# A change to a kernel

A Trainium2 kernel in Tile for eight cores. Each change is traced through the code before it is run; then its result is given, and at the end why.

## The inputs

From the reference program:

~~~python
kernel_name = 'mk_seq_postln_d1_jaxref_r4_b77ff8'
~~~

The reference program's inputs, by name, type and shape, before any split over the cores:

~~~text
L0_attn_x: bfloat16 [4, 1024, 256]
L0_attn_W_in: bfloat16 [256, 1160]
L0_attn_conv_w: bfloat16 [640, 4]
L0_attn_conv_b: bfloat16 [640]
L0_attn_dt_bias: bfloat16 [8]
L0_attn_A_log: bfloat16 [8]
L0_attn_D: bfloat16 [8]
L0_attn_norm_w: bfloat16 [512]
L0_attn_W_out: bfloat16 [512, 256]
L0_ffn_sg: bfloat16 [704, 256]
L0_ffn_su: bfloat16 [704, 256]
L0_ffn_sd: bfloat16 [256, 704]
L0_ffn_rg: bfloat16 [7, 704, 256]
L0_ffn_ru: bfloat16 [7, 704, 256]
L0_ffn_rd: bfloat16 [7, 256, 704]
L0_ffn_wr: bfloat16 [7, 256]
L0_ffn_rb: bfloat16 [7]
~~~

## The kernel

This version passes the check below. Lines that stand in the diff are not repeated here, as marked.

~~~python
import contextlib
# ... lines 2 to 7 stand in the diff
U32 = mybir.dt.uint32
ACT = mybir.ActivationFunctionType
ALU = mybir.AluOpType
GROUPS = [list(range(8))]
def input_shard_spec():
    return {}
def kernel(tc, ins, outs):
    nc = tc.nc
# ... lines 16 to 30 stand in the diff
            G.tensor_scalar(out=t[:], in0=src, scalar1=eps, scalar2=None, op0=ALU.add)
            G.tensor_tensor(out=dst[:], in0=t[:], in1=mhalf[:], op=ALU.pow)
        pid_sp = SP.partition_id()
        cw = cp.tile([128, 5, 4], BF, name="cw")
        SP.dma_start(out=cw[:], in_=ins["L0_attn_conv_w"][:, :].rearrange("(t p) k -> p t k", p=128))
        xt = bp.tile([128, 4, 256], BF, name="xt")
        SP.dma_start(out=xt[:], in_=x_d[bass.ds(pid_sp * 512, 512), :].rearrange("(c p) d -> p c d", p=128))
        W = bp.tile([128, 2, 1160], BF, name="W")
        SP.dma_start(out=W[:], in_=ins["L0_attn_W_in"][:, :].rearrange("(k p) n -> p k n", p=128))
        hal = cp.tile([128, 256], BF, name="hal")
        V.memset(hal[:], 0.0)
        hb = (pid_sp // 2) * 1024 + (pid_sp % 2) * 509
        SP.dma_start(out=hal[0:3, :], in_=x_d[bass.ds(hb, 3), :])
        pidi = cp.tile([128, 1], U32, name="pidi")
        S.dma_start(out=pidi[:], in_=nc.partition_id_tensor[:, :].partition_broadcast(128))
        alog = cp.tile([128, 8], BF, name="alog")
        S.dma_start(out=alog[:], in_=ins["L0_attn_A_log"][:].partition_broadcast(128))
        dtb8 = cp.tile([128, 8], BF, name="dtb8")
# ... lines 49 to 55 stand in the diff
        V.memset(cbr[:], 0.0)
        SP.dma_start(out=cbr[0:1, :], in_=ins["L0_attn_conv_b"][:].unsqueeze(0))
# ... lines 58 to 67 stand in the diff
        es = pid_sp % 7
        es_g = G.partition_id() % 7
        for nm, rt, sh in (("g", "L0_ffn_rg", "L0_ffn_sg"), ("u", "L0_ffn_ru", "L0_ffn_su")):
            a = eflat[:, noff:noff + 1536].rearrange("p (t h) -> p t h", t=6)
            b = eflat[:, noff + 1536:noff + 3072].rearrange("p (t h) -> p t h", t=6)
            noff += 3072
            ra = ins[rt][bass.ds(es, 1), :, :].squeeze(0)
            SP.dma_start(out=a[:, 0:5, :], in_=ra[0:640, :].rearrange("(t p) h -> p t h", p=128))
            G.dma_start(out=a[0:64, 5, :], in_=ins[rt][bass.ds(es_g, 1), :, :].squeeze(0)[640:704, :])
            rs_ = ins[sh]
            SP.dma_start(out=b[:, 0:5, :], in_=rs_[0:640, :].rearrange("(t p) h -> p t h", p=128))
            G.dma_start(out=b[0:64, 5, :], in_=rs_[640:704, :])
            own[nm] = (a, b)
        da = eflat[:, noff:noff + 1536].rearrange("p (k i) -> p k i", k=2)
        db = eflat[:, noff + 1536:noff + 3072].rearrange("p (k i) -> p k i", k=2)
        SP.dma_start(out=da[:, :, 0:704], in_=ins["L0_ffn_rd"][bass.ds(es, 1), :, :].squeeze(0).rearrange("(k p) i -> p k i", p=128))
# ... lines 84 to 98 stand in the diff
        G.affine_select(out=e127[:], in_=e127[:], pattern=[[0, 128]], base=-127, channel_multiplier=1, compare_op=ALU.is_equal, fill=0.0)
        maskt = cp.tile([128, 4, 128], BF, name="maskt")
        G.memset(maskt[:], 0.0)
        G.affine_select(out=maskt[:], in_=maskt[:], pattern=[[0, 4], [1, 128]], base=0, channel_multiplier=-1, compare_op=ALU.is_ge, fill=-1e38)
        hio3 = cp.tile([128, 8, 128], BF, name="hio")
        hio = hio3[:]
        G.iota(hio, pattern=[[1, 8], [0, 128]], base=0, channel_multiplier=0, allow_small_or_imprecise_dtypes=True)
        pio = cp.tile([128, 1], I32, name="pio")
        G.iota(pio[:], pattern=[[0, 1]], base=0, channel_multiplier=1)
        pb = cp.tile([128, 4], I32, name="pb")
        V.tensor_scalar(out=pb[:, 0:1], in0=pio[:], scalar1=7, scalar2=None, op0=ALU.bitwise_and)
        V.tensor_scalar(out=pb[:, 1:2], in0=pio[:], scalar1=3, scalar2=3, op0=ALU.arith_shift_right, op1=ALU.bitwise_and)
        V.tensor_scalar(out=pb[:, 2:3], in0=pio[:], scalar1=5, scalar2=None, op0=ALU.arith_shift_right)
        V.tensor_scalar(out=pb[:, 3:4], in0=pidi[:].bitcast(I32), scalar1=1, scalar2=None, op0=ALU.bitwise_and)
        pf = cp.tile([128, 4], F32, name="pf")
        V.tensor_copy(out=pf[:], in_=pb[:])
        pidf = cp.tile([128, 1], F32, name="pidf")
        V.tensor_copy(out=pidf[:], in_=pidi[:].bitcast(I32))
        rm = cp.tile([128, 4], F32, name="rm")
        chm = cp.tile([128, 4], F32, name="chm")
        for r in range(4):
            V.tensor_scalar(out=rm[:, r:r + 1], in0=pf[:, 1:2], scalar1=float(r), scalar2=None, op0=ALU.is_equal)
            V.tensor_scalar(out=chm[:, r:r + 1], in0=pf[:, 2:3], scalar1=float(r), scalar2=None, op0=ALU.is_equal)
        mE = cp.tile([128, 1], F32, name="mE")
        V.tensor_add(out=mE[:], in0=rm[:, 0:1], in1=rm[:, 2:3])
        mO = cp.tile([128, 1], F32, name="mO")
        V.tensor_add(out=mO[:], in0=rm[:, 1:2], in1=rm[:, 3:4])
        m01 = cp.tile([128, 1], F32, name="m01")
        V.tensor_add(out=m01[:], in0=rm[:, 0:1], in1=rm[:, 1:2])
        m23 = cp.tile([128, 1], F32, name="m23")
        V.tensor_scalar(out=m23[:], in0=m01[:], scalar1=-1.0, scalar2=1.0, op0=ALU.mult, op1=ALU.add)
        nm23 = cp.tile([128, 1], F32, name="nm23")
        V.tensor_scalar(out=nm23[:], in0=m23[:], scalar1=-1.0, scalar2=None, op0=ALU.mult)
        delta = cp.tile([128, 8, 128], BF, name="delta")
        V.tensor_scalar(out=delta[:], in0=hio, scalar1=pf[:, 0:1], scalar2=None, op0=ALU.is_equal)
        d8 = cp.tile([128, 8], F32, name="d8")
        V.tensor_copy(out=d8[:].unsqueeze(2), in_=delta[:, :, 0:1])
        t8 = cp.tile([128, 8], F32, name="t8")
        dtb = cp.tile([128, 1], F32, name="dtb")
        V.tensor_tensor(out=t8[:], in0=d8[:], in1=dtb8[:], op=ALU.mult)
        V.reduce_sum(out=dtb[:], in_=t8[:], axis=mybir.AxisListType.X)
        t8b = cp.tile([128, 8], F32, name="t8b")
        alg = cp.tile([128, 1], F32, name="alg")
        V.tensor_tensor(out=t8b[:], in0=d8[:], in1=alog[:], op=ALU.mult)
        V.reduce_sum(out=alg[:], in_=t8b[:], axis=mybir.AxisListType.X)
        eA = cp.tile([128, 1], F32, name="eA")
        S.preload_act_table_set("natural_log_exp_and_others")
        S.activation(out=eA[:], in_=alg[:], func=ACT.Exp)
        negA = cp.tile([128, 1], F32, name="negA")
        V.tensor_scalar(out=negA[:], in0=eA[:], scalar1=-1.0, scalar2=None, op0=ALU.mult)
        D8f = cp.tile([128, 8], F32, name="D8f")
        V.tensor_copy(out=D8f[:], in_=D8[:])
        dd_ = cp.tile([128, 8, 128], BF, name="ddiag")
        for h in range(8):
            V.tensor_scalar(out=dd_[:, h, :], in0=idb[:], scalar1=D8f[:, h:h + 1], scalar2=None, op0=ALU.mult)
        is7 = cp.tile([128, 1], F32, name="is7")
        V.tensor_scalar(out=is7[:], in0=pidf[:], scalar1=7.0, scalar2=None, op0=ALU.is_equal)
        n7 = cp.tile([128, 1], F32, name="n7")
        V.tensor_scalar(out=n7[:], in0=is7[:], scalar1=-1.0, scalar2=1.0, op0=ALU.mult, op1=ALU.add)
        idA = cp.tile([128, 128], BF, name="idA")
# ... lines 159 to 164 stand in the diff
        for k in range(4):
            for t in range(4):
                T.matmul(cps[k][:, t * 128:(t + 1) * 128], lhsT=cw[:, t, k:k + 1].to_broadcast([128, 128]), rhs=idb[:], start=True, stop=True)
            S.activation(out=cwb[:, k, 0:512], in_=cps[k][:], func=ACT.Copy)
        c4 = mm_ps(name="cw4")
        for k in range(4):
            T.matmul(c4[:, k * 128:(k + 1) * 128], lhsT=cw[:, 4, k:k + 1].to_broadcast([128, 128]), rhs=idb[:], start=True, stop=True)
        S.activation(out=cwb[:, :, 512:640], in_=c4[:].rearrange("p (k c) -> p k c", k=4), func=ACT.Copy)
        Wk = pre[:, 0:5120].rearrange("p (t k c) -> p t k c", t=2, k=4)
        for kt in range(2):
            for k in range(4):
                V.tensor_tensor(out=Wk[:, kt, k, :], in0=W[:, kt, 512:1152], in1=cwb[:, k, :], op=ALU.mult)
        Wdt = cp.tile([128, 2, 4, 8], BF, name="Wdt")
        for kt in range(2):
            V.tensor_copy(out=Wdt[:, kt], in_=W[:, kt, 1152:1160].unsqueeze(1).to_broadcast([128, 4, 8]))
        xT = bp.tile([128, 2, 516], BF, name="xT")
        hm = cp.tile([128, 256], BF, name="hm")
        V.tensor_scalar(out=hm[:], in0=hal[:], scalar1=pf[:, 3:4], scalar2=None, op0=ALU.mult)
        for kt in range(2):
            ps = tp_ps(name="xtp")
            for c in range(4):
                T.transpose(ps[:, c * 128:(c + 1) * 128], xt[:, c, kt * 128:(kt + 1) * 128], idb[:])
            V.tensor_copy(out=xT[:, kt, 3:515], in_=ps[:])
            ph = tp_ps(shape=(128, 128), name="htp")
            T.transpose(ph[:], hm[:, kt * 128:(kt + 1) * 128], idb[:])
            V.tensor_copy(out=xT[:, kt, 0:3], in_=ph[:, 0:3])
        pdt = mm_ps(shape=(128, 128), name="pdt")
        for c in range(4):
            for kt in range(2):
                T.matmul(pdt[32 * c:32 * c + 32, :], lhsT=Wdt[:, kt].rearrange("p r h -> p (r h)"), rhs=xT[:, kt, 3 + 128 * c:131 + 128 * c], start=(kt == 0), stop=(kt == 1))
        def ct(name, dt=F32):
            return cp.tile([128, 128], dt, name=name)
        av = ct("av")
        S.activation(out=av[:], in_=pdt[:], func=ACT.Abs, bias=dtb[:])
        vp = ct("vp")
        V.tensor_scalar(out=vp[:], in0=pdt[:], scalar1=dtb[:], scalar2=0.0, op0=ALU.add, op1=ALU.max)
        ee = ct("ee")
        S.activation(out=ee[:], in_=av[:], func=ACT.Exp, scale=-1.0)
        lnw = ct("lnw")
        S.activation(out=lnw[:], in_=ee[:], func=ACT.Ln, bias=1.0)
        dm = ct("dm")
        V.tensor_scalar(out=dm[:], in0=ee[:], scalar1=1.0, scalar2=-1.0, op0=ALU.add, op1=ALU.add)
        mk = ct("mk")
        V.tensor_scalar(out=mk[:], in0=dm[:], scalar1=0.0, scalar2=None, op0=ALU.is_equal)
        V.tensor_add(out=dm[:], in0=dm[:], in1=mk[:])
        rec = ct("rec")
        V.reciprocal(out=rec[:], in_=dm[:])
        V.tensor_mul(out=rec[:], in0=rec[:], in1=lnw[:])
        V.tensor_add(out=rec[:], in0=rec[:], in1=mk[:])
        V.tensor_mul(out=rec[:], in0=rec[:], in1=ee[:])
        dt = ct("dt")
        V.tensor_add(out=dt[:], in0=rec[:], in1=vp[:])
        aa = ct("aa")
        V.tensor_scalar(out=aa[:], in0=dt[:], scalar1=negA[:], scalar2=None, op0=ALU.mult)
        zero = ct("zero")
        V.memset(zero[:], 0.0)
        cum = ct("cum")
        V.tensor_tensor_scan(out=cum[:], data0=aa[:], data1=zero[:], initial=0.0, op0=ALU.add, op1=ALU.min)
        hi = ct("hi", BF)
        V.tensor_copy(out=hi[:], in_=cum[:])
        lo = ct("lo", BF)
        V.tensor_tensor(out=lo[:], in0=cum[:], in1=hi[:], op=ALU.subtract)
        pc = ct("pc", BF)
        V.tensor_scalar(out=pc[:], in0=hi[:], scalar1=mE[:], scalar2=None, op0=ALU.mult)
        V.scalar_tensor_tensor(out=pc[:], in0=lo[:], scalar=mO[:], in1=pc[:], op0=ALU.mult, op1=ALU.add)
        lh = ct("lh", BF)
        V.tensor_scalar(out=lh[:], in0=pc[:], scalar1=nm23[:], scalar2=m01[:], op0=ALU.mult, op1=ALU.add)
        vr = ct("vr", BF)
        V.tensor_scalar(out=vr[:], in0=pc[:], scalar1=m01[:], scalar2=m23[:], op0=ALU.mult, op1=ALU.add)
        lhc = cp.tile([128, 4, 128], BF, name="lhc")
        for c in range(4):
            V.tensor_scalar(out=lhc[:, c, :], in0=lh[:], scalar1=chm[:, c:c + 1], scalar2=None, op0=ALU.mult)
        rhD = cp.tile([128, 8, 128], BF, name="rhD")
        V.tensor_tensor(out=rhD[:], in0=delta[:], in1=vr[:].unsqueeze(1).to_broadcast([128, 8, 128]), op=ALU.mult)
        ec = ct("ec")
        S.activation(out=ec[:], in_=cum[:], func=ACT.Exp)
        dec = ct("dec")
        S.activation(out=dec[:], in_=cum[:], func=ACT.Exp, scale=-1.0, bias=cum[:, 127:128])
        V.tensor_mul(out=dec[:], in0=dec[:], in1=dt[:])
        t4 = ct("t4")
        V.tensor_scalar(out=t4[:], in0=ec[:], scalar1=rm[:, 0:1], scalar2=None, op0=ALU.mult)
        V.scalar_tensor_tensor(out=t4[:], in0=dt[:], scalar=rm[:, 1:2], in1=t4[:], op0=ALU.mult, op1=ALU.add)
        V.scalar_tensor_tensor(out=t4[:], in0=dec[:], scalar=rm[:, 2:3], in1=t4[:], op0=ALU.mult, op1=ALU.add)
        ptm = mm_ps(shape=(128, 128), name="ptm")
        T.transpose(ptm[:], t4[:], idf[:])
        tm = cp.tile([128, 4, 4, 8], F32, name="tm")
        V.tensor_copy(out=tm[:].rearrange("p c r h -> p (c r h)"), in_=ptm[:])
        pcd = mm_ps(shape=(128, 32), name="pcd")
        T.matmul(pcd[:].rearrange("p (c h) -> p c h", c=4), lhsT=e127[:], rhs=tm[:, :, 0, :], start=True, stop=True)
        cd = cp.tile([128, 4, 4], F32, name="cd")
        pcd3 = pcd[:].rearrange("p (c h) -> p c h", c=4)
        V.tensor_copy(out=cd[0:64], in_=pcd3[0:64, :, 0:4])
        V.tensor_copy(out=cd[64:128], in_=pcd3[64:128, :, 4:8])
        cpd = cp.tile([128, 4, 4], F32, name="cpd")
# ... lines 259 to 266 stand in the diff
            np_ = 128
            for (a, b, n) in blocks:
                kk, mp = a.shape[0], a.shape[1]
                np_ = min(np_, mp)
                T.matmul(ps[0:mp, off:off + n], lhsT=a, rhs=idA[0:kk, 0:n], start=True, stop=False)
                T.matmul(ps[0:mp, off:off + n], lhsT=b, rhs=idB[0:kk, 0:n], start=False, stop=True)
                off += n
            S.activation(out=dst, in_=ps[0:np_, 0:off], func=ACT.Copy)
        for kt in range(2):
            hs = slice(kt * 128, kt * 128 + 128)
            ga, gb = own["g"]
            ua, ub = own["u"]
            for j in (0, 2):
                wtrans(mgu[:, kt, 2 * j:2 * j + 4, :].rearrange("p a b -> p (a b)"),
                       [(ga[:, j, hs], gb[:, j, hs], 128), (ua[:, j, hs], ub[:, j, hs], 128),
                        (ga[:, j + 1, hs], gb[:, j + 1, hs], 128), (ua[:, j + 1, hs], ub[:, j + 1, hs], 128)])
            wtrans(mgu[:, kt, 8:11, :].rearrange("p a b -> p (a b)"),
                   [(ga[:, 4, hs], gb[:, 4, hs], 128), (ua[:, 4, hs], ub[:, 4, hs], 128),
                    (ga[0:64, 5, hs], gb[0:64, 5, hs], 64), (ua[0:64, 5, hs], ub[0:64, 5, hs], 64)])
        for j in (0, 2):
            wtrans(mdn[:, j:j + 2, :].rearrange("p a b -> p (a b)"),
                   [(da[:, k, i * 128:(i + 1) * 128], db[:, k, i * 128:(i + 1) * 128], 128) for i in (j, j + 1) for k in (0, 1)])
        wtrans(mdn[:, 4, :], [(da[:, k, 512:640], db[:, k, 512:640], 128) for k in (0, 1)])
        wtrans(mdn[0:64, 5, :], [(da[:, k, 640:704], db[:, k, 640:704], 128) for k in (0, 1)])
        hbuf = bp.tile([128, 256], BF, name="hbuf")
        G.memset(mdn[64:128, 5, :], 0.0)
        cc = stack.enter_context(tc.collective(replica_groups=GROUPS, shared_outs=[egu[:], edn[:], hall[:], oall[:]], sems=7))
        sg_, sd_, sh_, so_ = cc.sems[0], cc.sems[1], cc.sems[2], cc.sems[3:7]
        n0 = cc.remote_dma_broadcast_einops(egu[:], mgu[:].rearrange("p k a b -> p (k a b)"), remote_sem=sg_, repeat="R p f -> S p R f")
        n1 = cc.remote_dma_broadcast_einops(edn[:], mdn[:].rearrange("p a b -> p (a b)"), remote_sem=sd_, repeat="R p f -> S p R f")
        Ls = []
        for c in range(4):
            pd = d_ps()
            for hh in range(2):
                sl = slice(hh * 512, hh * 512 + 512)
                T.matmul(pd[:, sl], lhsT=lhc[:, c, :], rhs=rhD[:, 4 * hh:4 * hh + 4, :].rearrange("p a b -> p (a b)"), start=True, stop=False)
                T.matmul(pd[:, sl], lhsT=idb[:], rhs=maskt[:].rearrange("p a b -> p (a b)"), start=False, stop=True)
            L = bp.tile([128, 8, 128], BF, name=f"L{c}")
            lastL = S.activation(out=L[:].rearrange("p a b -> p (a b)"), in_=pd[:], func=ACT.Exp)
            Ls.append(L)
        zs = na[:, 0:2048].rearrange("p (c n) -> p c n", c=4)
        xs = na[:, 2048:4096].rearrange("p (c n) -> p c n", c=4)
        bcs = na[:, 4096:4608].rearrange("p (c n) -> p c n", c=4)
        bT = bp.tile([64, 4, 128], BF, name="bT")
        cT = na[:, 4608:5120].rearrange("p (c n) -> p c n", c=4)
        xdt = bp.tile([128, 4, 512], BF, name="xdt")
        xw = bp.tile([128, 4, 512], BF, name="xw")
        hl = na[:, 5120:7168].bitcast(F32).rearrange("p (c n) -> p c n", c=4)
        for c in range(4):
            pbc = mm_ps(shape=(128, 128), name="pbc")
            T.matmul(pbc[:], lhsT=onesb[:], rhs=cbr[:, 512:640], start=True, stop=False)
            px = mm_ps(name="px")
            T.matmul(px[:], lhsT=onesb[:], rhs=cbr[:, 0:512], start=True, stop=False)
            for k in range(4):
                for kt in range(2):
                    l = xT[:, kt, 128 * c + k:128 * c + k + 128]
                    last = (k == 3 and kt == 1)
                    T.matmul(px[:], lhsT=l, rhs=Wk[:, kt, k, 0:512], start=False, stop=last)
                    T.matmul(pbc[:], lhsT=l, rhs=Wk[:, kt, k, 512:640], start=False, stop=last)
            with tc.issue_after(lastL.ins):
                S.activation(out=bcs[:, c, :], in_=pbc[:], func=ACT.Silu)
                S.activation(out=xs[:, c, :], in_=px[:], func=ACT.Silu)
            pz = mm_ps(name="pz")
            for kt in range(2):
                T.matmul(pz[:], lhsT=xT[:, kt, 3 + 128 * c:131 + 128 * c], rhs=W[:, kt, 0:512], start=(kt == 0), stop=(kt == 1))
            with tc.issue_after(lastL.ins):
                S.activation(out=zs[:, c, :], in_=pz[:], func=ACT.Silu)
            pb_ = tp_ps(shape=(128, 128), name="bctp")
            T.transpose(pb_[:], bcs[:, c, :], idb[:])
            V.tensor_copy(out=bT[:, c, :], in_=pb_[0:64, :])
            V.tensor_copy(out=cT[0:64, c, :], in_=pb_[64:128, :])
            V.tensor_copy(out=cT[64:128, c, :], in_=pb_[64:128, :])
            x3 = xs[:, c, :].rearrange("p (h d) -> p h d", h=8)
            G.tensor_tensor(out=xw[:, c, :].rearrange("p (h d) -> p h d", h=8), in0=x3, in1=tm[:, c, 2, :].unsqueeze(2).to_broadcast([128, 8, 64]), op=ALU.mult)
            G.tensor_tensor(out=xdt[:, c, :].rearrange("p (h d) -> p h d", h=8), in0=x3, in1=tm[:, c, 1, :].unsqueeze(2).to_broadcast([128, 8, 64]), op=ALU.mult)
            pst = mm_ps(shape=(128, 256), name="pst")
            T.matmul(pst[0:64, :], lhsT=bcs[:, c, 0:64], rhs=xw[:, c, 0:256], start=True, stop=True)
            T.matmul(pst[64:128, :], lhsT=bcs[:, c, 0:64], rhs=xw[:, c, 256:512], start=True, stop=True)
            if c == 0:
                V.tensor_copy(out=hl[:, 1, :], in_=pst[:])
            else:
                hv = wp.tile([128, 256], F32, name="hv")
                V.tensor_tensor(out=hv[:].rearrange("p (h d) -> p h d", h=4), in0=hl[:, c, :].rearrange("p (h d) -> p h d", h=4), in1=cd[:, c, :].unsqueeze(2).to_broadcast([128, 4, 64]), op=ALU.mult)
                V.tensor_tensor(out=(hl[:, c + 1, :] if c < 3 else hbuf[:]), in0=hv[:], in1=pst[:], op=ALU.add)
        n2 = cc.remote_dma_broadcast_einops(hall[:], hbuf[:], remote_sem=sh_, repeat="R p f -> S p R f")
        cc.wait_inc(sh_, n2, acquire=[hall[:]])
        pys = []
        for c in range(4):
            pg = tp_ps(shape=(128, 128), dt=F32, name="pg")
            T.matmul(pg[:], lhsT=bT[:, c, :], rhs=cT[0:64, c, :], start=True, stop=True)
            gs = wp.tile([128, 128], BF, name="gs")
            V.tensor_copy(out=gs[:], in_=pg[:])
            M = Ls[c]
            V.tensor_tensor(out=M[:], in0=M[:], in1=gs[:].unsqueeze(1).to_broadcast([128, 8, 128]), op=ALU.mult)
            py = mm_ps(name=f"py{c}")
            for h in range(8):
                hsl = slice(h * 64, h * 64 + 64)
                T.matmul(py[:, hsl], lhsT=dd_[:, h, :], rhs=xs[:, c, hsl], start=(h == 0), stop=False, skip_group_check=True)
            for h in range(8):
                hsl = slice(h * 64, h * 64 + 64)
                T.matmul(py[:, hsl], lhsT=M[:, h, :], rhs=xdt[:, c, hsl], start=False, stop=False, skip_group_check=True)
            pys.append(py)
        pid_v = V.partition_id()
        hcs = na[:, 7168:8192].rearrange("p (c n) -> p c n", c=4)
        V.tensor_scalar(out=hcs[:, 0, :], in0=hall[:, bass.ds((pid_v // 2) * 2, 1), :].squeeze(1), scalar1=pf[:, 3:4], scalar2=None, op0=ALU.mult)
        for c in range(1, 4):
            hv2 = wp.tile([128, 256], F32, name="hv2")
            V.tensor_tensor(out=hv2[:].rearrange("p (h d) -> p h d", h=4), in0=hcs[:, 0, :].rearrange("p (h d) -> p h d", h=4), in1=cpd[:, c, :].unsqueeze(2).to_broadcast([128, 4, 64]), op=ALU.mult)
            V.tensor_tensor(out=hcs[:, c, :], in0=hv2[:], in1=hl[:, c, :], op=ALU.add)
        nwf = cp.tile([128, 4], F32, name="nwf")
        V.tensor_copy(out=nwf[:], in_=nw[:])
# ... lines 378 to 385 stand in the diff
            pyi = d_ps(shape=(128, 2, 512), name="pyi")
            for hh in range(2):
                T.matmul(pyi[:, hh, 0:256], lhsT=cT[64 * hh:64 * hh + 64, c, :], rhs=hcs[64 * hh:64 * hh + 64, c, :], start=True, stop=True)
            t1 = wp.tile([128, 512], BF, name="t1")
            V.tensor_tensor(out=t1[:].rearrange("p (a h d) -> p a h d", a=2, h=4), in0=pyi[:, :, 0:256].rearrange("p a (h d) -> p a h d", h=4),
                            in1=tm[:, c, 0, :].rearrange("p (a h) -> p a h", a=2).unsqueeze(3).to_broadcast([128, 2, 4, 64]), op=ALU.mult)
            T.matmul(py[:], lhsT=idb[:], rhs=t1[:], start=False, stop=True, skip_group_check=True)
            yz = wp.tile([128, 512], BF, name="yz")
            V.tensor_tensor(out=yz[:], in0=py[:], in1=zs[:, c, :], op=ALU.mult)
            ss = wp.tile([128, 1], F32, name="ss")
            sq = wp.tile([128, 512], BF, name="sq")
            S.activation(out=sq[:], in_=yz[:], func=ACT.Square, accum_out=ss[:])
            rs = wp.tile([128, 1], F32, name="rs")
            rsq(rs, ss[:], 512e-5)
            pyt = tp_ps(shape=(128, 4, 128), name="pyt")
            for k in range(4):
                T.transpose(pyt[:, k, :], yz[:, k * 128:(k + 1) * 128], idb[:])
            yT = wp.tile([128, 4, 128], BF, name="yT")
            V.tensor_copy(out=yT[:], in_=pyt[:])
            po = mm_ps(shape=(128, 256), name="po")
            for k in range(4):
                T.matmul(po[:], lhsT=yT[:, k, :], rhs=Wos[:, k, :], start=(k == 0), stop=(k == 3))
            r1 = wp.tile([128, 256], F32, name="r1")
            V.scalar_tensor_tensor(out=r1[:], in0=po[:], scalar=rs[:], in1=xt[:, c, :], op0=ALU.mult, op1=ALU.add)
            bs = wp.tile([128, 6], F32, name="bs")
            V.bn_stats(out=bs[:], in_=r1[:])
            mv = wp.tile([128, 2], F32, name="mv")
            V.bn_aggr(out=mv[:], in_=bs[:])
            rstd = wp.tile([128, 1], F32, name="rstd")
            rsq(rstd, mv[:, 1:2], 1e-5)
# ... lines 416 to 504 stand in the diff
~~~

## The check

Each version is built for the chip and then run in the instruction-level simulator with its race detector on. The run must end, and the outputs must be finite and agree with the reference within bounds. A version can fail by a data race, a semaphore race, a deadlock, NaN or inf, wrong values, a read of memory that it has not written, or a refusal by the build. The simulator fills memory that was never written with NaN and refuses most reads of bytes that still belong to an earlier tile. Tile gives a tile its slot at its first write; tiles of one tag take their slots in the order in which the code first writes them, while other ready work may be reordered; a deadlock over slots is found when the kernel is built.

## Change 1, to the kernel above

~~~diff
--- before.py
+++ after.py
@@ -2,6 +2,7 @@
 import concourse.bass as bass
 import concourse.tile as tile
 from concourse import mybir
+from concourse.dve_ops import TENSOR_MUL_SAT
 F32 = mybir.dt.float32
 BF = mybir.dt.bfloat16
 I32 = mybir.dt.int32
@@ -16,15 +17,18 @@
     V, S, G, T, SP = nc.vector, nc.scalar, nc.gpsimd, nc.tensor, nc.sync
     out = outs[0]
     x_d = ins["L0_attn_x"][:, :, :].flatten_outer_dims()
-    with contextlib.ExitStack() as stack, tc.sbuf_pool(name="const", bufs=1) as cp, tc.sbuf_pool(name="big", bufs=1) as bp, \
-            tc.sbuf_pool(name="work", bufs=2) as wp, tc.psum_pool(name="ps", bufs=1) as pp:
+    with tc.sbuf_pool(name="glob", bufs=1) as gp, tc.psum_pool(name="ps", bufs=1) as pp, contextlib.ExitStack() as stack:
+        mstack = contextlib.ExitStack()
+        cp = mstack.enter_context(tc.sbuf_pool(name="const", bufs=1))
+        bp = mstack.enter_context(tc.sbuf_pool(name="big", bufs=1))
+        wp = mstack.enter_context(tc.sbuf_pool(name="work", bufs=2))
         def mm_ps(shape=(128, 512), dt=F32, name="mm"):
             return pp.tile(list(shape), dt, name=name, tag="mm", bufs=4)
         def tp_ps(shape=(128, 512), dt=BF, name="tp"):
             return pp.tile(list(shape), dt, name=name, tag="tp", bufs=2)
         def d_ps(shape=(128, 1024), dt=F32, name="dps"):
             return pp.tile(list(shape), dt, name=name, tag="d", bufs=1)
-        mhalf = cp.tile([128, 1], F32, name="mhalf")
+        mhalf = gp.tile([128, 1], F32, name="mhalf")
         G.memset(mhalf[:], -0.5)
         def rsq(dst, src, eps):
             t = wp.tile([128, 1], F32, name="rsqt")
@@ -49,7 +53,7 @@
         S.dma_start(out=dtb8[:], in_=ins["L0_attn_dt_bias"][:].partition_broadcast(128))
         D8 = cp.tile([128, 8], BF, name="D8")
         S.dma_start(out=D8[:], in_=ins["L0_attn_D"][:].partition_broadcast(128))
-        rb8 = cp.tile([128, 8], BF, name="rb8")
+        rb8 = gp.tile([128, 8], BF, name="rb8")
         V.memset(rb8[:], -1e30)
         S.dma_start(out=rb8[:, 0:7], in_=ins["L0_ffn_rb"][:].partition_broadcast(128))
         cbr = cp.tile([128, 640], BF, name="cbr")
@@ -58,10 +62,10 @@
         nw = cp.tile([128, 4], BF, name="nw")
         SP.dma_start(out=nw[:], in_=ins["L0_attn_norm_w"][:].rearrange("(k p) -> p k", p=128))
         own = {}
-        egu = bp.tile([128, 8, 2816], BF, name="egu")
-        edn = bp.tile([128, 8, 1536], BF, name="edn")
-        hall = bp.tile([128, 8, 256], BF, name="hall")
-        oall = bp.tile([128, 8, 1024], BF, name="oall")
+        egu = gp.tile([128, 8, 2816], BF, name="egu")
+        edn = gp.tile([128, 8, 1536], BF, name="edn")
+        hall = gp.tile([128, 8, 256], BF, name="hall")
+        oall = gp.tile([128, 8, 1024], BF, name="oall")
         na = bp.tile([128, 9216], BF, name="na")
         eflat = na
         noff = 0
@@ -84,15 +88,15 @@
         SP.dma_start(out=db[:, :, 0:704], in_=ins["L0_ffn_sd"][:, :].rearrange("(k p) i -> p k i", p=128))
         Wo = bp.tile([128, 4, 256], BF, name="Wo")
         SP.dma_start(out=Wo[:], in_=ins["L0_attn_W_out"][:, :].rearrange("(k p) n -> p k n", p=128))
-        wr = cp.tile([128, 256], BF, name="wr")
+        wr = gp.tile([128, 256], BF, name="wr")
         V.memset(wr[:], 0.0)
         SP.dma_start(out=wr[0:7, :], in_=ins["L0_ffn_wr"][:, :])
-        idb = cp.tile([128, 128], BF, name="idb")
+        idb = gp.tile([128, 128], BF, name="idb")
         G.memset(idb[:], 1.0)
         G.affine_select(out=idb[:], in_=idb[:], pattern=[[-1, 128]], base=0, channel_multiplier=1, compare_op=ALU.is_equal, fill=0.0)
         idf = cp.tile([128, 128], F32, name="idf")
         V.tensor_copy(out=idf[:], in_=idb[:])
-        onesb = cp.tile([128, 128], BF, name="onesb")
+        onesb = gp.tile([128, 128], BF, name="onesb")
         V.memset(onesb[:], 1.0)
         e127 = cp.tile([128, 128], F32, name="e127")
         G.memset(e127[:], 1.0)
@@ -159,6 +163,15 @@
         V.tensor_scalar(out=idA[:], in0=idb[:], scalar1=n7[:], scalar2=None, op0=ALU.mult)
         idB = cp.tile([128, 128], BF, name="idB")
         V.tensor_scalar(out=idB[:], in0=idb[:], scalar1=is7[:], scalar2=None, op0=ALU.mult)
+        io16 = gp.tile([128, 1024], mybir.dt.float16, name="io16")
+        G.iota(io16[:], pattern=[[1, 1024]], base=0, channel_multiplier=0, allow_small_or_imprecise_dtypes=True)
+        tri = gp.tile([128, 128], BF, name="tri")
+        G.memset(tri[:], 1.0)
+        G.affine_select(out=tri[:], in_=tri[:], pattern=[[1, 128]], base=0, channel_multiplier=-1, compare_op=ALU.is_gt, fill=0.0)
+        z8 = gp.tile([128, 8], F32, name="z8")
+        G.memset(z8[:], 0.0)
+        iof = gp.tile([128, 8], F32, name="iof")
+        G.iota(iof[:], pattern=[[1, 8]], base=0, channel_multiplier=0, allow_small_or_imprecise_dtypes=True)
         pre = bp.tile([128, 7680], BF, name="pre")
         cwb = pre[:, 5120:7680].rearrange("p (k c) -> p k c", k=4)
         cps = [mm_ps(name=f"cw{k}") for k in range(4)]
@@ -259,8 +272,8 @@
         V.tensor_copy(out=cpd[:, 1, :], in_=cd[:, 0, :])
         V.tensor_mul(out=cpd[:, 2, :], in0=cpd[:, 1, :], in1=cd[:, 1, :])
         V.tensor_mul(out=cpd[:, 3, :], in0=cpd[:, 2, :], in1=cd[:, 2, :])
-        mgu = bp.tile([128, 2, 11, 128], BF, name="mgu")
-        mdn = bp.tile([128, 6, 256], BF, name="mdn")
+        mgu = gp.tile([128, 2, 11, 128], BF, name="mgu")
+        mdn = gp.tile([128, 6, 256], BF, name="mdn")
         def wtrans(dst, blocks):
             ps = mm_ps(name="wtp")
             off = 0
@@ -378,8 +391,8 @@
         Wos = Wo
         for k in range(4):
             V.tensor_scalar(out=Wos[:, k, :], in0=Wo[:, k, :], scalar1=nwf[:, k:k + 1], scalar2=512 ** 0.5, op0=ALU.mult, op1=ALU.mult)
-        x1f = bp.tile([128, 4, 256], F32, name="x1f")
-        x1b = xw[:, 0:2, :].rearrange("p a b -> p (a b)").rearrange("p (c n) -> p c n", c=4)
+        x1f = gp.tile([128, 4, 256], F32, name="x1f")
+        x1b = gp.tile([128, 4, 256], BF, name="x1b")
         x1l = xw[:, 2:4, :].rearrange("p a b -> p (a b)").rearrange("p (c n) -> p c n", c=4)
         for c in range(4):
             py = pys[c]
@@ -416,89 +429,185 @@
             V.tensor_scalar(out=x1f[:, c, :], in0=r1[:], scalar1=mv[:, 0:1], scalar2=rstd[:], op0=ALU.subtract, op1=ALU.mult)
             V.tensor_copy(out=x1b[:, c, :], in_=x1f[:, c, :])
             V.tensor_tensor(out=x1l[:, c, :], in0=x1f[:, c, :], in1=x1b[:, c, :], op=ALU.subtract)
-        wf = W[:].rearrange("p k n -> p (k n)")
-        x1T = wf[:, 0:1024].rearrange("p (k n) -> p k n", k=2)
-        x1lT = wf[:, 1024:2048].rearrange("p (k n) -> p k n", k=2)
+        wrT = cp.tile([128, 2, 8], BF, name="wrT")
+        for kt in range(2):
+            ps = tp_ps(shape=(128, 128), name="wrtp")
+            T.transpose(ps[:], wr[:, kt * 128:(kt + 1) * 128], idb[:])
+            V.tensor_copy(out=wrT[:, kt, :], in_=ps[:, 0:8])
+        x1T = gp.tile([128, 2, 512], BF, name="x1T")
+        x1lT = W[:].rearrange("p k n -> p (k n)")[:, 0:1024].rearrange("p (k n) -> p k n", k=2)
         for c in range(4):
             for (src, dst) in ((x1b, x1T), (x1l, x1lT)):
                 ps = tp_ps(shape=(128, 2, 128), name="x1tp")
                 for kt in range(2):
                     T.transpose(ps[:, kt, :], src[:, c, kt * 128:(kt + 1) * 128], idb[:])
                 V.tensor_copy(out=dst[:, :, c * 128:(c + 1) * 128], in_=ps[:])
-        wrT = cp.tile([128, 2, 8], BF, name="wrT")
-        for kt in range(2):
-            ps = tp_ps(shape=(128, 128), name="wrtp")
-            T.transpose(ps[:], wr[:, kt * 128:(kt + 1) * 128], idb[:])
-            V.tensor_copy(out=wrT[:, kt, :], in_=ps[:, 0:8])
-        iof = cp.tile([128, 8], F32, name="iof")
-        G.iota(iof[:], pattern=[[1, 8]], base=0, channel_multiplier=0, allow_small_or_imprecise_dtypes=True)
-        Wt = cp.tile([128, 4, 8], F32, name="Wt")
-        for c in range(4):
-            pl = tp_ps(shape=(128, 8), dt=F32, name="pl")
+        pl = tp_ps(shape=(128, 4, 8), dt=F32, name="pl")
+        for c in range(4):
             for n, src in enumerate((x1T, x1lT)):
                 for kt in range(2):
-                    T.matmul(pl[:], lhsT=src[:, kt, c * 128:(c + 1) * 128], rhs=wrT[:, kt, :], start=(n == 0 and kt == 0), stop=(n == 1 and kt == 1))
-            lg = wp.tile([128, 8], F32, name="lg")
-            V.tensor_tensor(out=lg[:], in0=pl[:], in1=rb8[:], op=ALU.add)
-            mx = wp.tile([128, 8], F32, name="mx")
-            V.max(out=mx[:], in_=lg[:])
-            mi = wp.tile([128, 8], U32, name="mi")
-            V.max_index(out=mi[:], in_max=mx[:], in_values=lg[:])
-            mif = wp.tile([128, 2], F32, name="mif")
-            V.tensor_copy(out=mif[:], in_=mi[:, 0:2])
-            w2 = wp.tile([128, 4], F32, name="w2")
-            V.tensor_tensor(out=w2[:, 0:1], in0=mx[:, 0:1], in1=mx[:, 1:2], op=ALU.subtract)
-            with tc.issue_after(lastL.ins):
-                S.activation(out=w2[:, 1:2], in_=w2[:, 0:1], func=ACT.Tanh, scale=0.5)
-            V.tensor_scalar(out=w2[:, 2:3], in0=w2[:, 1:2], scalar1=0.5, scalar2=0.5, op0=ALU.mult, op1=ALU.add)
-            V.tensor_scalar(out=w2[:, 3:4], in0=w2[:, 1:2], scalar1=-0.5, scalar2=0.5, op0=ALU.mult, op1=ALU.add)
-            a1 = wp.tile([128, 8], F32, name="a1")
-            V.tensor_scalar(out=a1[:], in0=iof[:], scalar1=mif[:, 0:1], scalar2=w2[:, 2:3], op0=ALU.is_equal, op1=ALU.mult)
-            a2 = wp.tile([128, 8], F32, name="a2")
-            V.tensor_scalar(out=a2[:], in0=iof[:], scalar1=mif[:, 1:2], scalar2=w2[:, 3:4], op0=ALU.is_equal, op1=ALU.mult)
-            V.tensor_tensor(out=Wt[:, c, :], in0=a1[:], in1=a2[:], op=ALU.add)
+                    T.matmul(pl[:, c, :], lhsT=src[:, kt, c * 128:(c + 1) * 128], rhs=wrT[:, kt, :], start=(n == 0 and kt == 0), stop=(n == 1 and kt == 1))
+        lg = gp.tile([128, 4, 8], F32, name="lg")
+        V.tensor_tensor(out=lg[:], in0=pl[:], in1=rb8[:].unsqueeze(1).to_broadcast([128, 4, 8]), op=ALU.add)
+        mstack.close()
+        ep = stack.enter_context(tc.sbuf_pool(name="moe", bufs=1))
+        wp = stack.enter_context(tc.sbuf_pool(name="work2", bufs=2))
         cc.wait_inc(sg_, n0, acquire=[egu[:]])
         cc.wait_inc(sd_, n1, acquire=[edn[:]])
-        acc = x1f
-        hT = None
-        for hb2, e in zip((0, 1) * 4, (7, 0, 1, 2, 3, 4, 5, 6)):
-            hT = pre[:, hb2 * 3072:hb2 * 3072 + 3072].rearrange("p (j n) -> p j n", j=6)
-            wg = egu[:, e, :].rearrange("p (k a b) -> p k a b", k=2, a=11)
+        gu = [egu[:, e, :].rearrange("p (k a b) -> p k a b", k=2, a=11) for e in range(8)]
+        dn = [edn[:, e, :].rearrange("p (a b) -> p a b", a=6) for e in range(8)]
+        hT = ep.tile([128, 6, 512], BF, name="hT")
+        wg = gu[7]
+        for j in range(6):
+            pgt = mm_ps(name="pgt")
+            for kt in range(2):
+                T.matmul(pgt[:], lhsT=wg[:, kt, 2 * j, :], rhs=x1T[:, kt, :], start=(kt == 0), stop=(kt == 1))
+            sg = wp.tile([128, 512], BF, name="sgs")
+            if j < 5:
+                put = mm_ps(name="put")
+                for kt in range(2):
+                    T.matmul(put[:], lhsT=wg[:, kt, 2 * j + 1, :], rhs=x1T[:, kt, :], start=(kt == 0), stop=(kt == 1))
+                S.activation(out=sg[:], in_=pgt[:], func=ACT.Silu)
+                V.tensor_tensor(out=hT[:, j, :], in0=sg[:], in1=put[:], op=ALU.mult)
+            else:
+                S.activation(out=sg[0:64, :], in_=pgt[0:64, :], func=ACT.Silu)
+                V.tensor_tensor(out=hT[0:64, 5, :], in0=sg[0:64, :], in1=pgt[64:128, :], op=ALU.mult)
+        B48 = [128, 4, 8]
+        mx = ep.tile([128, 4, 8], F32, name="mx")
+        mi = ep.tile([128, 4, 8], U32, name="mi")
+        with tc.high_priority():
+            for c in range(4):
+                V.max(out=mx[:, c, :], in_=lg[:, c, :])
+                V.max_index(out=mi[:, c, :], in_max=mx[:, c, :], in_values=lg[:, c, :])
+            mif = ep.tile([128, 4, 2], F32, name="mif")
+            V.tensor_copy(out=mif[:], in_=mi[:, :, 0:2])
+            ohs = []
+            for k in range(2):
+                oh = ep.tile([128, 4, 8], F32, name=f"oh{k}")
+                V.tensor_tensor(out=oh[:], in0=iof[:].unsqueeze(1).to_broadcast(B48), in1=mif[:, :, k:k + 1].to_broadcast(B48), op=ALU.is_equal)
+                ohs.append(oh)
+            mb = ep.tile([128, 4, 8], BF, name="mb")
+            V.tensor_tensor(out=mb[:], in0=ohs[0][:], in1=ohs[1][:], op=ALU.add)
+            pr = tp_ps(shape=(128, 5, 8), dt=F32, name="pr")
+            for c in range(5):
+                srcs = [(onesb, k) for k in range(min(c, 4))] + ([(tri, c)] if c < 4 else [])
+                for n, (l, k) in enumerate(srcs):
+                    T.matmul(pr[:, c, :], lhsT=l[:], rhs=mb[:, k, :], start=(n == 0), stop=(n == len(srcs) - 1))
+            rk = ep.tile([128, 5, 8], F32, name="rk")
+            V.tensor_copy(out=rk[:], in_=pr[:])
+            incl = ep.tile([128, 8], F32, name="incl")
+            V.tensor_tensor_scan(out=incl[:], data0=rk[:, 4, :], data1=z8[:], initial=0.0, op0=ALU.add, op1=ALU.add)
+            offs = ep.tile([128, 8], F32, name="offs")
+            V.tensor_tensor(out=offs[:], in0=incl[:], in1=rk[:, 4, :], op=ALU.subtract)
+            cI = ep.tile([1, 16], I32, name="cI")
+            V.tensor_scalar(out=cI[:, 0:8], in0=rk[0:1, 4, :], scalar1=1.0, scalar2=None, op0=ALU.max)
+            V.tensor_copy(out=cI[:, 8:16], in_=offs[0:1, :])
+            rke = ep.tile([128, 4, 8], F32, name="rke")
+            V.scalar_tensor_tensor(out=rke[:], in0=rk[:, 0:4, :], scalar=1.0, in1=mb[:], op0=ALU.add, op1=ALU.mult)
+            V.tensor_scalar(out=rke[:], in0=rke[:], scalar1=-1.0, scalar2=None, op0=ALU.add)
+            EN = [mybir.EngineType.PE, mybir.EngineType.Activation, mybir.EngineType.DVE]
+            nreg, oreg = [], []
+            for e in range(7):
+                nreg.append(nc.values_load(cI[0:1, e:e + 1], engines=EN, min_val=1, max_val=512, skip_runtime_bounds_check_because="a token count of 512 rows, floored at one"))
+                oreg.append(nc.values_load(cI[0:1, 8 + e:9 + e], engines=EN, min_val=0, max_val=1024, skip_runtime_bounds_check_because="a running sum of 1024 slots"))
+                for eng in (T, S, V):
+                    eng.move_shape([eng.shape_register(e)], [[(1, nreg[e])]])
+        Xe = ep.tile([128, 7, 2, 512], BF, name="Xe")
+        for e in range(7):
+            Pe = wp.tile([128, 4, 512], BF, name="Pe")
+            rv, rt, rs_ = V.shape_register(e), T.shape_register(e), S.shape_register(e)
+            for c in range(4):
+                V.tensor_scalar(out=Pe[:, c, :].shape_from_register(rv), in0=io16[:, 0:512].shape_from_register(rv), scalar1=rke[:, c, e:e + 1], scalar2=None, op0=ALU.is_equal)
+            for kt in range(2):
+                px = tp_ps(dt=F32, name="px")
+                for c in range(4):
+                    T.matmul(px[:].shape_from_register(rt), lhsT=x1b[:, c, kt * 128:(kt + 1) * 128], rhs=Pe[:, c, :].shape_from_register(rt), start=(c == 0), stop=(c == 3))
+                S.activation(out=Xe[:, e, kt, :].shape_from_register(rs_), in_=px[:].shape_from_register(rs_), func=ACT.Copy)
+        acc = d_ps(shape=(128, 4, 256), name="acc")
+        for c in range(4):
             for j in range(6):
+                kk = 128 if j < 5 else 64
+                T.matmul(acc[:, c, :], lhsT=hT[0:kk, j, c * 128:(c + 1) * 128], rhs=dn[7][0:kk, j, :], start=(c % 2 == 0 and j == 0), stop=False, skip_group_check=True)
+        st = ep.tile([128, 4, 8], F32, name="st")
+        V.tensor_tensor(out=st[:], in0=rk[:, 0:4, :], in1=offs[:].unsqueeze(1).to_broadcast(B48), op=ALU.add)
+        th = ep.tile([128, 4], F32, name="th")
+        V.tensor_tensor(out=th[:].unsqueeze(2), in0=mx[:, :, 0:1], in1=mx[:, :, 1:2], op=ALU.subtract)
+        S.activation(out=th[:], in_=th[:], func=ACT.Tanh, scale=0.5)
+        P12, dw = [], []
+        for k in range(2):
+            sk = ep.tile([128, 4, 8], F32, name=f"sk{k}")
+            V.tensor_tensor(out=sk[:], in0=st[:], in1=ohs[k][:], op=ALU.mult)
+            slot = ep.tile([128, 4], F32, name=f"slot{k}")
+            V.reduce_sum(out=slot[:], in_=sk[:], axis=mybir.AxisListType.X)
+            P = ep.tile([128, 4, 1024], BF, name=f"P{k}")
+            for c in range(4):
+                V.tensor_scalar(out=P[:, c, :], in0=io16[:], scalar1=slot[:, c:c + 1], scalar2=None, op0=ALU.is_equal)
+            P12.append(P)
+            wk = ep.tile([128, 4], F32, name=f"wk{k}")
+            V.tensor_scalar(out=wk[:], in0=th[:], scalar1=(0.5, -0.5)[k], scalar2=0.5, op0=ALU.mult, op1=ALU.add)
+            dk = ep.tile([128, 4, 128], BF, name=f"dw{k}")
+            for c in range(4):
+                V.tensor_scalar(out=dk[:, c, :], in0=idb[:], scalar1=wk[:, c:c + 1], scalar2=None, op0=ALU.mult)
+            dw.append(dk)
+        PT = ep.tile([128, 8, 512], BF, name="PT")
+        def combine(sl):
+            ps = tp_ps(dt=F32, name="ptp")
+            for c in range(4):
+                for k in range(2):
+                    T.matmul(ps[:, c * 128:(c + 1) * 128], lhsT=P12[k][:, c, sl * 128:sl * 128 + 128], rhs=dw[k][:, c, :], start=(k == 0), stop=(k == 1))
+            S.activation(out=PT[:, sl, :], in_=ps[:], func=ACT.Copy)
+        SW = 1536
+        YT = [ep.tile([128, SW], BF, name=f"YT{kt}") for kt in range(2)]
+        hTe = [ep.tile([128, 6, 512], BF, name=f"hTe{i}") for i in range(2)]
+        for i in range(2):
+            G.memset(hTe[i][64:128, 5, :], 0.0)
+        for e in range(7):
+            rt, rs_, rv = T.shape_register(e), S.shape_register(e), V.shape_register(e)
+            h = hTe[e % 2]
+            for j in range(6):
+                bg = mm_ps(name="bg")
+                for kt in range(2):
+                    T.matmul(bg[:].shape_from_register(rt), lhsT=gu[e][:, kt, 2 * j, :], rhs=Xe[:, e, kt, :].shape_from_register(rt), start=(kt == 0), stop=(kt == 1))
                 if j < 5:
-                    pgt = mm_ps(name="pgt")
-                    put = mm_ps(name="put")
+                    bu = mm_ps(name="bu")
                     for kt in range(2):
-                        T.matmul(pgt[:], lhsT=wg[:, kt, 2 * j, :], rhs=x1T[:, kt, :], start=(kt == 0), stop=(kt == 1))
-                    for kt in range(2):
-                        T.matmul(put[:], lhsT=wg[:, kt, 2 * j + 1, :], rhs=x1T[:, kt, :], start=(kt == 0), stop=(kt == 1))
-                    sg = wp.tile([128, 512], BF, name="sg")
-                    S.activation(out=sg[:], in_=pgt[:], func=ACT.Silu)
-                    V.tensor_tensor(out=hT[:, j, :], in0=sg[:], in1=put[:], op=ALU.mult)
+                        T.matmul(bu[:].shape_from_register(rt), lhsT=gu[e][:, kt, 2 * j + 1, :], rhs=Xe[:, e, kt, :].shape_from_register(rt), start=(kt == 0), stop=(kt == 1))
+                    up, rows = bu[:], slice(0, 128)
                 else:
-                    pgt = mm_ps(name="pgt")
-                    for kt in range(2):
-                        T.matmul(pgt[:], lhsT=wg[:, kt, 10, :], rhs=x1T[:, kt, :], start=(kt == 0), stop=(kt == 1))
-                    sg = wp.tile([128, 512], BF, name="sg")
-                    S.activation(out=sg[0:64, :], in_=pgt[0:64, :], func=ACT.Silu)
-                    V.tensor_tensor(out=hT[0:64, 5, :], in0=sg[0:64, :], in1=pgt[64:128, :], op=ALU.mult)
-            wd = edn[:, e, :].rearrange("p (a b) -> p a b", a=6)
-            for c in range(4):
-                pyd = tp_ps(shape=(128, 256), dt=F32, name="pyd")
+                    up, rows = bg[64:128, :], slice(0, 64)
+                sg = wp.tile([128, 512], BF, name="sgd")
+                S.activation(out=sg[rows, :].shape_from_register(rs_), in_=bg[rows, :].shape_from_register(rs_), func=ACT.Silu)
+                V.custom_op(TENSOR_MUL_SAT, out=h[rows, j, :].shape_from_register(rv), in0=sg[rows, :].shape_from_register(rv), in1=up.shape_from_register(rv), s0=3.0e38, s1=-3.0e38)
+            for kt in range(2):
+                b = mm_ps(name="yd")
                 for j in range(6):
-                    kk = 128 if j < 5 else 64
-                    T.matmul(pyd[:], lhsT=hT[0:kk, j, c * 128:(c + 1) * 128], rhs=wd[0:kk, j, :], start=(j == 0), stop=(j == 5))
-                V.scalar_tensor_tensor(out=acc[:, c, :], in0=pyd[:], scalar=(1.0 if e == 7 else Wt[:, c, e:e + 1]), in1=acc[:, c, :], op0=ALU.mult, op1=ALU.add)
-        ob = bp.tile([128, 4, 256], BF, name="ob")
+                    T.matmul(b[:].shape_from_register(rt), lhsT=dn[e][:, j, kt * 128:(kt + 1) * 128], rhs=h[:, j, :].shape_from_register(rt), start=(j == 0), stop=(j == 5))
+                if kt == 0:
+                    S.activation(out=YT[0][:, bass.ds(oreg[e], 512)], in_=b[:], func=ACT.Copy)
+                else:
+                    V.tensor_copy(out=YT[1][:, bass.ds(oreg[e], 512)], in_=b[:])
+        for sl in range(8):
+            combine(sl)
+        Ys = ep.tile([128, 8, 256], BF, name="Ys")
+        for sl in range(8):
+            ps = tp_ps(shape=(128, 2, 128), name="ytp")
+            for kt in range(2):
+                T.transpose(ps[:, kt, :], YT[kt][:, sl * 128:sl * 128 + 128], idb[:])
+            S.activation(out=Ys[:, sl, :], in_=ps[:].rearrange("p a b -> p (a b)"), func=ACT.Copy)
+        ob = ep.tile([128, 4, 256], BF, name="ob")
         ov = oall[:].rearrange("p r f -> p (r f)").rearrange("p (c r d) -> p c r d", c=4, r=8)
         for c in range(4):
+            for sl in range(8):
+                T.matmul(acc[:, c, :], lhsT=PT[:, sl, c * 128:(c + 1) * 128], rhs=Ys[:, sl, :], start=False, stop=(sl == 7), skip_group_check=True)
+            r2 = wp.tile([128, 256], F32, name="r2")
+            V.tensor_tensor(out=r2[:], in0=acc[:, c, :], in1=x1f[:, c, :], op=ALU.add)
             bs = wp.tile([128, 6], F32, name="bs")
-            V.bn_stats(out=bs[:], in_=acc[:, c, :])
+            V.bn_stats(out=bs[:], in_=r2[:])
             mv = wp.tile([128, 2], F32, name="mv")
             V.bn_aggr(out=mv[:], in_=bs[:])
             rstd = wp.tile([128, 1], F32, name="rstd")
             rsq(rstd, mv[:, 1:2], 1e-5)
-            V.tensor_scalar(out=ob[:, c, :], in0=acc[:, c, :], scalar1=mv[:, 0:1], scalar2=rstd[:], op0=ALU.subtract, op1=ALU.mult)
+            V.tensor_scalar(out=ob[:, c, :], in0=r2[:], scalar1=mv[:, 0:1], scalar2=rstd[:], op0=ALU.subtract, op1=ALU.mult)
             n3 = cc.remote_dma_broadcast_einops(ov[:, c], ob[:, c, :], remote_sem=so_[c], repeat="R p f -> S p R f")
             cc.wait_inc(so_[c], n3, acquire=[ov[:, c]])
             SP.dma_start(out=out[:, :, :].flatten_outer_dims().rearrange("(r c p) d -> c p r d", r=8, p=128)[c], in_=ov[:, c])
~~~

### Trace

1. Hunks in order.
 - Import of `TENSOR_MUL_SAT`.
 - Pools: new `gp` ("glob"); `cp`, `bp`, `wp` move onto `mstack`; `mhalf` to `gp`.
 - `rb8`, `egu`, `edn`, `hall`, `oall`, `wr`, `idb`, `onesb`, `mgu`, `mdn`, `x1f`, `x1b` to `gp`.
 - New constants `io16`, `tri`, `z8`; `iof` moved earlier, to `gp`.
 - Router: `wrT` moved earlier, `x1T` in `gp`, `x1lT` over `W`, one `pl` tile of tag tp, new `lg`.
 - `mstack.close()`, then pools `moe` and `work2`.
 - Expert 7 dense into `hT`; routing (`mx`, `mi`, `mb`, `pr`, `rk`, `offs`, `cI`), shape registers, gather `Xe`.
 - `acc` in tag d; slot matrices `P12`, weights `dw`, `PT`.
 - Seven expert passes with register widths, `yd` banks into `YT`, combine, output from `r2`.

2. Space, first phase, per partition with 32-byte padding.
 - `gp`: 45056 + 24576 + 4096 + 16384 + 512 + 256 + 256 + 2048 + 256 + 5632 + 3072 + 4096 + 2048 + 2048 + 128 + 128 = 110592.
 - `bp`: na 18432, xt 2048, W 4640, Wo 2048, pre 15360, xT 2080, L 8192, bT 1024, xdt 4096, xw 4096, hbuf 512 = 62528.
 - `cp`: large tiles 23168, cw/cd/cpd 192, 28 small ones 896 = 24256.
 - `wp`: (hv 1024, hv2 1024, gs 256, t1 1024, yz 1024, sq 1024, yT 1024, r1 1024, six small 192) x 2 = 15232.
 - Total 212608 against about 208 KiB. It fits, narrowly.
 - Second phase: 110592 + about 72 KB + about 15 KB, well inside.

3. Does anything use a closed pool after `mstack.close()`? Later reads are `idb`, `onesb`, `tri`, `io16`, `iof`, `z8`, `lg`, `x1T`, `x1b`, `x1f`, `mhalf`, `egu`, `edn`, `oall`: all `gp`. `x1l`, `x1lT` and `wrT` end with the `pl` matmuls. `rsq` closes over `wp`, which is rebound to `work2` before its next call. The one open source is `hbuf` in `bp`, read by a remote send; Tile's release depends on all accessors of a tile, so reuse waits for that send as far as it is an accessor. Nothing printed contradicts that.

4. PSUM slots: mm 4 banks, tp 2, d 4 KiB = 2; total 8. `acc` is [128,4,256] fp32 = 4096 bytes, two banks. For c=0, j=0 `start` is true and clears bank 0; c=1 has start False on columns 256..511, finds clear bits and overwrites; c=2 opens bank 1. The later `PT` matmuls use start False on set bits and add. The Trainium skill's PSUM page gives exactly this: one `first_mm` per bank, later groups on disjoint columns. No other `start=True` falls in `acc`. In `pl` and `pr` each group finishes before the next one starts in code order; data of a finished group is not cleared. Correct.

5. Are the routing numbers right? The pad expert has logit -1e30, so the top two lie in 0..6. `mb` marks two per token, 512 tokens: counts sum to 1024. `tri` keeps k < token (is_gt with i - p), so `rk[:, c]` is an exclusive rank: earlier chunks through `onesb`, the same chunk through `tri`. `rk[:,4]` is the count on every partition. `incl - count = offs`, exclusive. `rke` is rank where chosen, else -1. Integers up to 1024 are exact in fp16 `io16` (values to 1023) and fp32. With an empty expert n = 1, column 0 of `Pe` is all zero and gives a zero column, which the next expert overwrites. Sound.

6. Bounds of `YT`: `oreg` at most 1024, plus 512 = 1536 = `SW`. In bounds. Expert e stores [offs, offs+512); expert e+1 starts at offs + count and overwrites the tail. After e=6 all of 0..1023 holds proper columns; only 0..1023 is read by `ytp`. All stores to `YT[0]` are on ScalarE and all to `YT[1]` on VectorE, and Tile keeps overlapping writes to one tile in the order of the code, with waits. Final values would be right.

7. Widths inside an expert. Take e=0 with n around 146 (1024/7).
 - `Pe` is written for n columns by V and read for n by T.
 - `px` is written n, read n by S.
 - `Xe[:, e, kt]` is written n, read n.
 - `bg`/`bu` are written n, read n by `activation` and `custom_op`.
 - `h` rows are written n, read n; rows 64..127 of j=5 come from `G.memset(hTe[i][64:128, 5, :], 0.0)`, and the matching rows of `dn` from `G.memset(mdn[64:128, 5, :], 0.0)`.
 Each reader's width matches its writer's. `custom_op` has one PSUM input (`up`) and one SBUF input, within the VectorE limit.

8. Now the down projection. Writer: `T.matmul(b[:].shape_from_register(rt), ...)` writes n columns of `b = mm_ps(name="yd")`. Reader, kt=0: `S.activation(out=YT[0][:, bass.ds(oreg[e], 512)], in_=b[:], func=ACT.Copy)`. Reader, kt=1: `V.tensor_copy(out=YT[1][...], in_=b[:])`. Both read all 512 columns, with no shape register. Who wrote columns n..511 of `b`? Only the six matmuls write the tile, each of width n. With n = 146, columns 146..511 (1464 bytes per partition) are untouched under the name `yd`.

9. Could those columns be covered otherwise? The slot is one of four mm banks. Its earlier tenants are `bg`/`bu` of the same expert (also n wide) and before them the dense `pgt`/`put`, full 512. So the bytes hold finite leftovers, not NaN, and step 6 shows that they are overwritten in `YT` before use. A `start=True` matmul clears only written bits, over the bank, and writes no data there. Thus the numbers would survive, but the check refuses most reads of bytes that still belong to an earlier tile, and these do. Only n = 512 would avoid it; with a total of 1024, at most two of the seven experts can have 512, so some expert reads stale columns on any input.

10. Remaining places. `P12`, `PT`, `Ys`, `dw` are full-width writes before full-width reads. `YT` columns 0..1023 are all written before `ytp`. Output `ob` and `n3` waits are unchanged in form; `r2` replaces `acc`. `acc` c=0 is read by V while PE works on c=1 in the same bank; Tile serializes two engines on one bank of a tensor. The removal of the old expert loop takes no collective wait with it: both `wait_inc` on `sg_` and `sd_` stay.

11. Ranking. Routing, space, accumulation and pool reuse close. The fault left is the full-width read of a `yd` bank that only n columns were written into, first met at expert 0, kt=0 unless its count is 512. It depends on no schedule. The remaining doubt is whether the register-shaped matmul counts as claiming the tile's whole range. Forecast: refusal of a read of another tile's bytes.

Verdict before the run: it reads memory that it has not written, or goes out of bounds (chance of passing: 27 in 100).

### Result

The version read memory that it had not written, or went out of bounds.

~~~text
concourse.bass_interp.WorkerFailure: Worker process crashed during simulation: 1 (exit code 1), 2 (exit code 1), 3 (exit code 1), 4 (exit code 1), 5 (exit code 1), 6 (exit code 1), 7 (exit code 1), 8 (exit code 1)
Worker 1 raised RuntimeError: Attempt to read data for psum tensor yd_1487 (id: 116) accessed memory that's potentially conflicting with
- pgt_1063 (line 26, id: 88)
(The other workers' errors are in this exception's `raised`, and on stderr.)
~~~

## Trying a fix

Steps 8 and 9 found this fault: `yd_1487` is a down-projection bank whose matmuls write only the register's width, while both copies read 512 columns. The leftovers belong to `pgt_1063`, a dense gate tile. One full-width write of each `yd` tile before its matmuls is needed.

~~~diff
--- before.py
+++ after.py
@@ -581,4 +581,5 @@
             for kt in range(2):
                 b = mm_ps(name="yd")
+                V.memset(b[:], 0.0)
                 for j in range(6):
                     T.matmul(b[:].shape_from_register(rt), lhsT=dn[e][:, j, kt * 128:(kt + 1) * 128], rhs=h[:, j, :].shape_from_register(rt), start=(j == 0), stop=(j == 5))
~~~

The memset makes all 512 fp32 columns belong to `yd`; the start matmul overwrites the expert's own columns, and the zero tail in `YT` is overwritten by the next expert or lies past column 1023. No space is added, and the bank's earlier readers precede the memset in code, so no slot cycle appears. The risk is a fault hidden later, in the combine or the register-offset stores; nothing printed points to one. Chance of passing: 77 in 100.

The patched version passed the check.

The run confirms that one `V.memset(b[:], 0.0)` before each `yd` group lets both 512-column copies pass; the patched version was not run on a chip. The patch only quiets the check: it makes the tail belong to `yd`, but by the code the tail is overwritten or never read in `YT` with and without it, so the outputs are the same. It gives up a matmul group starting before VectorE has cleared its bank: 14 added writes, two for each of seven experts. The other register-shaped banks, `px`, `bg` and `bu`, are read at the width written and need no such line.

## Why change 1 failed

The deciding rule comes from the check: most reads of bytes that still belong to an earlier tile are refused, these two copies' among them, even where the values read are later overwritten. Before the change the down projection had fixed widths: its matmuls wrote all 256 columns of `pyd[:]`, and the VectorE reader took those same columns.

By the code a chip would not be harmed (not run): the next expert stores at `oreg` over the tail, and columns from 1024 up are never read, `ytp` taking 0 to 1023 only.

The trace in hindsight. The forecast was right. Step 8 decided it, by setting the register-shaped matmul beside the full-width `in_=b[:]`; step 9, which named the dense `pgt`/`put` as earlier owners, holds too. The space sums recount to 212608, and 366 columns of 4 bytes give 1464. The n of 146 was an average, not a printed count. The result settles the doubt in step 11: a register-shaped matmul does not claim the tile's whole range. Step 3's closing on `hbuf` rested partly on whether the remote send counts as an accessor of the tile; the failing run does not settle that, though the patched version keeps that code and passed.

To carry over. When a matmul's width becomes register-held, compare it with the width of every reader of that PSUM tile. For most reads, every column that is read from a rotating slot must first be written under the same tile, even where the copied tail is overwritten later; a read kept to the written width meets the rule as well.
